# A change to a kernel

A Trainium2 kernel in Tile. Each change is traced through the code before it is run; then its result is given, and at the end why.

## The inputs

From the reference program:

~~~python
kernel_name = 'mk_decoder_postln_d4_seqx_r8_d5ea24'
~~~

The reference program's inputs, by name, type and shape:

~~~text
x: float32 [32, 64, 128]
ctx_1024: float32 [32, 64, 128]
mask_1x1xSxS2_bk0: bool [1, 1, 64, 64]
mask_Bx1x1xS2_ik0: int32 [32, 1, 1, 64]
mask_1x1xSxS2_ik0: int32 [1, 1, 64, 64]
L0_attn_wq: float32 [128, 128]
L0_attn_bq: float32 [128]
L0_attn_wk: float32 [128, 128]
L0_attn_bk: float32 [128]
L0_attn_wv: float32 [128, 128]
L0_attn_bv: float32 [128]
L0_attn_wo: float32 [128, 128]
L0_attn_bo: float32 [128]
L0_xattn_Wq_c: float32 [128, 128]
L0_xattn_bq_c: float32 [128]
L0_xattn_Wk_s: float32 [128, 128]
L0_xattn_bk_s: float32 [128]
L0_xattn_Wv_s: float32 [128, 128]
L0_xattn_bv_s: float32 [128]
L0_xattn_Wq_s: float32 [128, 128]
L0_xattn_bq_s: float32 [128]
L0_xattn_Wk_c: float32 [128, 128]
L0_xattn_bk_c: float32 [128]
L0_xattn_Wv_c: float32 [128, 128]
L0_xattn_bv_c: float32 [128]
L0_xattn_Wg: float32 [128, 256]
L0_xattn_bg: float32 [128]
L0_ffn_wqkv: float32 [2, 128, 1536]
L0_ffn_q_scale: float32 [2, 64]
L0_ffn_k_scale: float32 [2, 64]
L0_ffn_wo: float32 [2, 512, 128]
L0_ffn_ln_g: float32 [2, 128]
L0_ffn_ln_b: float32 [2, 128]
L0_ffn_w1: float32 [2, 128, 682]
L0_ffn_b1: float32 [2, 682]
L0_ffn_w2: float32 [2, 341, 128]
L0_ffn_b2: float32 [2, 128]
L1_attn_wq: float32 [1024, 128]
L1_attn_w_kv_down: float32 [64, 128]
L1_attn_w_k_up: float32 [1024, 64]
L1_attn_w_v_up: float32 [1024, 64]
L1_attn_wo: float32 [128, 1024]
L1_xattn_Wq: float32 [128, 128]
L1_xattn_Wk: float32 [128, 128]
L1_xattn_Wv: float32 [128, 128]
L1_xattn_Wo: float32 [128, 128]
L1_xattn_bo: float32 [128]
L1_ffn_Wr: float32 [8, 128]
L1_ffn_br: float32 [8]
L1_ffn_W1: float32 [8, 512, 128]
L1_ffn_b1: float32 [8, 512]
L1_ffn_W2: float32 [8, 128, 512]
L1_ffn_b2: float32 [8, 128]
L2_attn_Wq: float32 [128, 128]
L2_attn_bq: float32 [128]
L2_attn_Wk: float32 [128, 128]
L2_attn_bk: float32 [128]
L2_attn_Wv: float32 [128, 128]
L2_attn_bv: float32 [128]
L2_attn_Wo: float32 [128, 128]
L2_attn_bo: float32 [128]
L2_xattn_Wq: float32 [128, 128]
L2_xattn_bq: float32 [128]
L2_xattn_Wk: float32 [128, 128]
L2_xattn_bk: float32 [128]
L2_xattn_Wv: float32 [128, 128]
L2_xattn_bv: float32 [128]
L2_xattn_Wo: float32 [128, 128]
L2_xattn_bo: float32 [128]
L2_ffn_gate_w: float32 [128, 8]
L2_ffn_gate_b: float32 [8]
L2_ffn_w1: float32 [8, 128, 512]
L2_ffn_b1: float32 [8, 512]
L2_ffn_w2: float32 [8, 512, 128]
L2_ffn_b2: float32 [8, 128]
L3_attn_Wq: float32 [128, 128]
L3_attn_bq: float32 [128]
L3_attn_Wk: float32 [128, 128]
L3_attn_bk: float32 [128]
L3_attn_Wv: float32 [128, 128]
L3_attn_bv: float32 [128]
L3_attn_Wo: float32 [128, 128]
L3_attn_bo: float32 [128]
L3_attn_token_positions: int32 [256]
L3_xattn_Wq: float32 [128, 128]
L3_xattn_bq: float32 [128]
L3_xattn_Wk: float32 [128, 128]
L3_xattn_bk: float32 [128]
L3_xattn_Wv: float32 [128, 128]
L3_xattn_bv: float32 [128]
L3_ffn_kernel: bfloat16 [128, 128]
L3_ffn_input_scale: float32 [1]
L3_ffn_kernel_scale: float32 [1]
L3_ffn_bias: bfloat16 [128]
~~~

## The kernel

This version passes the check below. Parts that the changes do not touch are left out, as marked.

~~~python
import math
from contextlib import ExitStack
import ml_dtypes
import numpy as np
import concourse.bass as bass
import concourse.tile as tile
from concourse import mybir
from concourse._compat import with_exitstack
F32 = mybir.dt.float32
BF16 = mybir.dt.bfloat16
I32 = mybir.dt.int32
U8 = mybir.dt.uint8
U32 = mybir.dt.uint32
AF = mybir.ActivationFunctionType
ALU = mybir.AluOpType
AX = mybir.AxisListType
P = 128
B, S, D = 32, 64, 128
NT = B * S
NBLK = 4
TB = NT // NBLK
BPB = B // NBLK
TPB = TB // P
# ... lines 24 to 34 left out
def _constants():
# ... lines 36 to 73 left out
    base = (half + f(0.4 * 64)) / f(1.4 * 64)
# ... lines 75 to 95 left out
        self.rows, self.n, self.at, self.pieces = rows, 0, {}, []
# ... lines 97 to 99 left out
        self.at[name] = (self.n, a.shape[1], a.shape[0])
# ... lines 101 to 107 left out
def _packs(i):
# ... lines 109 to 116 left out
    first = ("ident", "ident2", "causal", "head4", "r0")
    late = ("first", "base1", "base2", "less1", "last2", "token", "rank8", "tri")
# ... lines 119 to 188 left out
    at = {n: pk.at for n, pk in packs.items()}
# ... lines 190 to 215 left out
def bc(ap, axis, n):
    ap = ap.unsqueeze(axis)
    shape = list(ap.shape)
    shape[axis] = n
    return ap.to_broadcast(shape)
class Steps:
    def __init__(self):
        self.work, self.fixed = {}, []
    def at(self, step, place, f):
        self.work.setdefault((step, place), []).append(f)
# ... lines 226 to 236 left out
class Decoder:
    def __init__(self, ctx, tc, ins, at, out):
        self.tc, self.nc, self.ins, self.at, self.out = tc, tc.nc, ins, at, out
        pool = lambda name, **k: ctx.enter_context(tc.tile_pool(name=name, bufs=1, **k))
        self.keep, self.work = pool("keep"), None
# ... lines 242 to 250 left out
    def sb(self, shape, tag, bufs, dt=F32):
        return self.work.tile(shape, dt, tag=tag, name=tag, bufs=bufs)
    def q2(self, shape, name, dt=F32):
        return self.work.tile(shape, dt, tag="q2", name=name, bufs=self.NQ[0])
    def q4(self, shape, name, dt=F32):
        return self.work.tile(shape, dt, tag="q4", name=name, bufs=self.NQ[1])
    def const(self, shape, name, dt=F32, bufs=1):
        return self.keep.tile(shape, dt, tag=name, name=name, bufs=bufs)
    def once(self, shape, name, dt=F32):
# ... lines 260 to 268 left out
        tag, bufs = self.ROTATING.get(name, ("w_" + name, 1))
# ... lines 270 to 280 left out
    def tt(self, out, a, b, op, eng=None):
        (eng or self.nc.vector).tensor_tensor(out=out, in0=a, in1=b, op=op)
    def setup(self):
# ... lines 284 to 330 left out
        for n in range(2):
            v = self.const([P, BPB, 8, 2, 9], f"v8_{n}")
            self.set_ones(v, nc.gpsimd)
            self.v8.append(v)
    def set_ones(self, v, eng):
        first = eng.memset(v, 0.0)
        eng.memset(v[0:64, :, :, 0, 8:9], 1.0)
        eng.memset(v[64:128, :, :, 1, 8:9], 1.0)
        return first.ins
    def clear(self, sp, first):
# ... lines 341 to 346 left out
        def part(dst, o, n, m, d):
            v = dst[o : o + P * n * m, :].rearrange("(p n m) d -> p n m d", n=n, m=m)
            i = self.nc.sync.dma_start(v, bc(zero[0][:, 0:m, 0:d], 1, n))
            self.cleared.append(i.ins)
        sp.at(first, 7, start)
        parts = [(self.sorted_x, i * P * 15, 5, 3, XR) for i in range(9)]
        parts += [(self.chosen_x, 0, 5, 1, XR), (self.token_y[1], 0, 16, 1, D)]
        for i, p in enumerate(parts):
            sp.at(first + 1 + 2 * i, 7, lambda p=p: part(*p))
    def ready_for(self, function, behind):
# ... lines 357 to 370 stand in the diff
            nc.vector.bn_aggr(mv[:, t, :], st[:, t, :])
        r = self.rstd(mv[:, :, 1], TPB)
        x = self.const([P, TPB, D], "x", bufs=6)
        for t in range(TPB):
            nc.vector.tensor_scalar(
                x[:, t, :], z[:, t, :], mv[:, t, 0:1], r[:, t : t + 1], ALU.subtract, ALU.mult
            )
        if last:
# ... lines 379 to 387 left out
    def residual(self, x, row):
        r = self.q2([P, TPB, D], "resid")
        self.tt(r, x, bc(row, 1, TPB), ALU.add, self.nc.gpsimd)
        return r
    def norm(self, blk, z, pool=True, number=False, part=(0, TPB)):
        self.normed(blk, z, self.moments(blk, z, number, part), pool, part)
    def moments(self, blk, z, number=False, part=(0, TPB)):
# ... lines 395 to 401 stand in the diff
            nc.vector.bn_aggr(mv[:, t, :], st[:, t, :])
        r = self.rstd(mv[:, 0:n, 1], n)
        if t0 == 0:
            full = self.xfull[blk] = self.const([P, TPB, XR], "x", bufs=5)
            self.xt[blk], self.xT[blk] = full[:, :, 0:D], None
            if number:
                nc.gpsimd.tensor_copy(
                    full.bitcast(I32)[:, :, D:], bc(self.tokens[:, blk * TPB : (blk + 1) * TPB], 2, XR - D)
                )
        return mv, r
    def normed(self, blk, z, moments, pool=True, part=(0, TPB)):
        nc = self.nc
        (t0, n), (mv, r) = part, moments
        x = self.xt[blk]
        half = n // 2 if pool == "both" else 0
        if half or pool is None or pool:
            eng = nc.gpsimd if pool and not half else nc.vector
            for t in range(half, n):
                eng.tensor_scalar(
                    x[:, t0 + t, :], z[:, t0 + t, :], mv[:, t, 0:1], r[:, t : t + 1], ALU.subtract, ALU.mult
                )
        if half or pool is False:
            nb = self.negated(moments, n)
            for t in range(half or n):
                nc.scalar.activation(
                    x[:, t0 + t, :], z[:, t0 + t, :], AF.Identity, bias=nb[:, t : t + 1], scale=r[:, t : t + 1]
                )
    def negated(self, moments, n):
        mv, r = moments
        nb = self.sb([P, TPB], "nb", 3)
        self.nc.vector.scalar_tensor_tensor(nb[:, 0:n], mv[:, 0:n, 0], -1.0, r[:, 0:n], ALU.mult, ALU.mult)
# ... lines 433 to 436 left out
    def turn_x(self, blk, part=(0, TPB)):
        t0, n = part
# ... lines 439 to 445 left out
        t0, n = part
# ... lines 447 to 454 left out
    def attn8_prep(self, blk, w, src, rope, scale, setup, quick):
# ... lines 456 to 463 left out
        def turned(wname, bname, x, tab, o):
# ... lines 465 to 503 left out
        def values(v):
            x = src(blk)
            p3 = self.ps8("G", "vps").rearrange("p (b h d) -> p b h d", h=8, d=8)
            wv = w["wv"].rearrange("p (h u d) -> p h u d", u=2, d=8)
            for b in range(BPB):
                for u in range(2):
                    self.mm(p3[64 * u : 64 * u + 64, b], x[:, b * S : (b + 1) * S], wv[:, :, u, :])
            for u in range(2):
                r = slice(64 * u, 64 * u + 64)
                nc.scalar.copy(v[r, :, :, u, 0:8], p3[r])
        return got, (k_part, q_part, v_part), keys, values
    def attn8_scores(self, blk, pp, gg, prep, mask):
        nc = self.nc
        qT, kx = prep["q"], prep["k"]
        ps = self.ps8("S", "s8")
        kind, m = mask[0], mask[0] and getattr(self, mask[1])
        for h in range(2):
# ... lines 521 to 523 left out
            if kind == "all":
                self.mm(o.rearrange("p (h k) -> p h k", k=S), self.identb, bc(m, 1, 8), True, False)
            elif kind == "batch":
                n = blk * 4 + 2 * pp
                self.mm(o4, self.identb, bc(m[:, n : n + 2, :], 2, 4), True, False)
            elif kind == "heads":
                o2 = o.rearrange("p (n c) -> p n c", n=2)
                self.mm(o2, self.ident2, bc(m[:, g * 256 : (g + 1) * 256], 1, 2), True, False)
                low = m[0:64, 1024 + g * 256 : 1024 + (g + 1) * 256].rearrange("p (h k) -> p h k", k=S)[:, 0:4:2, :]
                self.mm(o4[:, :, 0:4:2, :], self.ident2[0:64, :], bc(low, 1, 2), False, False)
        for i in range(2):
            for j in range(2):
                for h in range(2):
                    r = slice(64 * gg + 32 * h, 64 * gg + 32 * h + 32)
                    for b2 in range(2):
# ... lines 539 to 541 left out
                        self.mm(o, qT[r, t], kx[j][r, :, t], kind is None, kind is None or (i == 1 and j == 1))
        s3 = ps.rearrange("p (h k) -> p h k", k=S)
        mx = self.sb([P, 16], "mx8", 4)
        nc.vector.tensor_reduce(mx, s3, AX.X, ALU.max)
        pr = self.q4([P, 16, S], "p8")
        self.tt(pr, s3, bc(mx, 2, S), ALU.subtract)
        return pr
    def attn8_turn(self, pr):
        flat = pr.rearrange("p h k -> p (h k)")
        out = []
        for h in range(2):
# ... lines 553 to 556 left out
            o = self.q2([P, 4, P], "pT")
            self.nc.scalar.copy(o, ps)
            out.append(o)
        return out
    def attn8(self, sp, base, name, src=None, rope=None, scale=1.0, row=None, mask=(None, None), has_out=True, split=False, number=False, turned=None, ahead=None, held=False):
# ... lines 562 to 568 stand in the diff
            if has_out and "bv" in w:
                ps = self.ps8("G", "bvps")
                self.mm(ps[:, 0:D], w["bv"].to_broadcast([P, P]), w["wo"])
                setup["row"] = self.sb([P, D], "borow", 2)
                self.tt(setup["row"], ps[:, 0:D], row, ALU.add)
            if rope is None and "bq" in w:
                setup["bqs"] = self.sb([P, 1], "bqs", 2)
                nc.vector.tensor_scalar(setup["bqs"], w["bq"], scale, None, ALU.mult)
        def prepare(blk, i):
            if i == 0 and blk not in prep:
                prep[blk] = self.attn8_prep(blk, setup["w"], src, rope, scale, setup, quick and blk == 0)
            prep[blk][1][i]()
        def early(blk, i):
            n = BPB * 8 * 2 * 9
            at = blk * (n + TB)
            if i == 0:
                prep[blk] = self.attn8_prep(blk, self.w[name], src, None, scale, setup, False)
                v = prep[blk][0]["v"] = self.big[:, at : at + n].rearrange("p (b h u d) -> p b h u d", h=8, u=2, d=9)
                self.after(self.set_ones(v, nc.vector if blk % 2 else nc.gpsimd), [self.summed])
                return
            got, _, keys, values = prep[blk]
# ... lines 590 to 592 left out
            else:
                values(got["v"])
        def score(n):
            m, gg = divmod(n, 2)
            blk, pp = divmod(m, 2)
            prs[n] = self.attn8_scores(blk, pp, gg, prep[blk][0], mask)
        def exps(n):
            nc.scalar.activation(prs[n], prs[n], AF.Exp)
        def turn_p(n):
            pTs[n] = self.attn8_turn(prs.pop(n))
        def values(n):
            m, gg = divmod(n, 2)
            blk, pp = divmod(m, 2)
            if gg == 0:
                os_[m] = self.ps8("G", "o8")
            o, v = os_[m], prep[blk][0]["v"]
            for i in range(2):
                for h in range(2):
                    for j in range(2):
                        hp = 4 * gg + 2 * h + j
                        c = i * 144 + hp * 18
                        for b2 in range(2):
                            self.mm(
                                o[64 * b2 : 64 * b2 + 64, c : c + 18],
                                pTs[n][h][:, 2 * i + j, 64 * b2 : 64 * b2 + 64],
                                v[:, 4 * pp + 2 * i + b2, hp].rearrange("p u d -> p (u d)"),
                            )
            pTs.pop(n)
            if gg:
                normal(m)
        def normal(m):
            o3 = os_.pop(m)[:, 0:288].rearrange("p (n h d) -> p n h d", n=2, d=9)
            rec = self.sb([P, 2, 16], "rec", 3)
            nc.vector.reciprocal(rec, o3[:, :, :, 8])
            a = self.sb([P, 2, D], "a256", 3)
            self.tt(a.rearrange("p n (h d) -> p n h d", d=8), o3[:, :, :, 0:8], bc(rec, 3, 8), ALU.mult)
            os_[m] = a
        def turn_a(m):
            ps = self.ps8("G", "aT")
            a = os_.pop(m)
            for i in range(2):
                nc.tensor.transpose(ps[:, i * P : (i + 1) * P], a[:, i, :], self.ident)
            aT = self.sb([P, 2, P], "aT", 2)
            nc.scalar.copy(aT, ps[:, 0:256].rearrange("p (n q) -> p n q", q=P))
            os_[m] = aT
        def resid(blk):
            rs[blk] = self.xt[blk] if setup["row"] is None else self.residual(self.xt[blk], setup["row"])
        def out(m):
            blk, i = divmod(m, 2)
            if i == 0:
                zs[blk] = self.q2([P, TPB, D], "z")
            z, x = (t[:, 2 * i : 2 * i + 2, :] for t in (zs[blk], rs[blk]))
            if has_out:
                ps = self.ps8("G", "y8")
                aT = os_.pop(m)
                for j in range(2):
                    self.mm(ps[:, j * D : (j + 1) * D], aT[:, j, :], setup["w"]["wo"])
                self.tt(z, ps[:, 0:256].rearrange("p (t d) -> p t d", d=D), x, ALU.add)
            else:
                self.tt(z, os_.pop(m), x, ALU.add, nc.vector if halved(blk) else nc.gpsimd)
        def halved(blk):
            return split and blk == NBLK - 1
        def turn(blk, part):
            if turned is None:
                self.turn_x(blk, part)
            else:
                turned(blk, part)
# ... lines 660 to 668 stand in the diff
            for i in range(3):
                for blk in range(m):
                    sp.at(step, place + 0.1 * i, lambda blk=blk, i=i: early(blk, i))
        for blk in range(NBLK):
            for i in range(3):
# ... lines 674 to 696 stand in the diff
        st, cols = [{} for _ in range(NBLK)], {}
        def start():
            w = self.w[name]
            for n, b, f in (("hbg", "bg", 0.5), ("bqc", "bqc", s), ("bqs", "bqs", s)):
                cols[n] = self.once([P, 1], "c_" + n)
                nc.vector.tensor_scalar(cols[n], w[b], f, None, ALU.mult)
# ... lines 703 to 713 left out
        def values(blk):
            w = self.w[name]
            xT, cT = self.xT[blk], self.ctxT[blk]
            v = st[blk]["v"] = self.q4([P, BPB, D], "vx")
            for h in range(2):
                ps = self.ps8("G", "vps")
                for j in range(4):
                    t = slice((4 * h + j) * S, (4 * h + j + 1) * S)
                    self.mm(ps[0:64, j * D : (j + 1) * D], cT[:, t], w["wvs"])
                    self.mm(ps[64:128, j * D : (j + 1) * D], xT[:, t], w["wvc"])
                nc.scalar.copy(v[:, 4 * h : 4 * h + 4, :], ps.rearrange("p (b d) -> p b d", d=D))
        def score(blk):
# ... lines 726 to 728 left out
            for n in range(4):
                for u, (q, k) in enumerate((("qc", "ks"), ("qs", "kc"))):
# ... lines 731 to 734 left out
            mx = self.sb([P, 8], "mx8", 4)
            nc.vector.tensor_reduce(mx, s3, AX.X, ALU.max)
            p = st[blk]["p"] = self.q2([P, 8, S], "px")
            self.tt(p, s3, bc(mx, 2, S), ALU.subtract)
            nc.scalar.activation(p, p, AF.Exp)
            sm = self.sb([P, 8], "rec", 3)
            nc.vector.tensor_reduce(sm, p, AX.X, ALU.add)
            nc.vector.reciprocal(sm, sm)
            self.tt(p, p, bc(sm, 2, S), ALU.mult, nc.gpsimd)
# ... lines 744 to 756 left out
        def gate(blk):
# ... lines 758 to 776 left out
        for blk in range(NBLK):
# ... lines 778 to 798 left out
    def scores64(self, qT, kT, nh):
# ... lines 800 to 812 left out
        mx = self.sb([P, 2, nh], "mx8", 4)
# ... lines 814 to 851 left out
    def tiles64(self, sp, first, n, project, twist, turn, nh, wo, done):
        st = {}
# ... lines 854 to 870 left out
        def values(i):
            pTs, v = st[i]
            st[i] = self.values64(pTs, v)
        def out(i):
            oT = st.pop(i)
            if i % 2 == 0:
                ys[i // 2] = self.ps8("G", "y64")
            y = ys[i // 2][:, (i % 2) * D : (i % 2 + 1) * D]
            w = wo(i)
            for m in range(nh):
                self.mm(y, oT[m // 4][:, m % 4, :], w[:, m * D : (m + 1) * D], m == 0, m == nh - 1)
            if i % 2:
                done(i, ys.pop(i // 2)[:, 0:256].rearrange("p (t d) -> p t d", d=D))
# ... lines 884 to 889 left out
    def local_transformer(self, sp, base, names):
        nc = self.nc
        cur, tabs = {}, []
        def tables():
# ... lines 894 to 911 left out
        def where(i):
            return i // 16, (i // 4) % NBLK, i % 4
        def project(i):
# ... lines 915 to 929 left out
            rn = self.sb([P, 16], "rn", 3)
            nc.vector.tensor_reduce(rn, sq, AX.X, ALU.add)
# ... lines 932 to 934 left out
        def twist(i, t):
# ... lines 936 to 939 left out
            self.tt(t1, t1, bc(rn, 2, 64), ALU.mult, nc.gpsimd)
            return t1
        def turn(t1):
            qk = []
            for c in range(2):
                d = self.q2([P, 4, P], f"qk{c}")
                self.turned64(t1[:, 8 * c : 8 * c + 8, :], d)
                qk.append([d])
            return qk
# ... lines 949 to 955 left out
        def normed(l, blk):
            x1 = x1s[l, blk]
            xs = self.q2([P, TPB, D], "xs")
            sh = self.ps8("G", "shps")[:, 0:256].rearrange("p (t d) -> p t d", d=64)
            self.mm(sh, self.c["shift"], x1[:, :, 64:128])
# ... lines 961 to 967 stand in the diff
            r = self.rstd(mv[:, :, 1], TPB)
            for t in range(TPB):
                nc.vector.tensor_scalar(
                    xs[:, t, :], xs[:, t, :], mv[:, t, 0:1], r[:, t : t + 1], ALU.subtract, ALU.mult
                )
            ff[l, blk] = xs
# ... lines 974 to 982 left out
        def hidden(l, blk):
            w, hT = self.w[names[l]], ff[l, blk]
            hs = []
            for j, (o, n) in enumerate(HCH):
# ... lines 987 to 991 left out
                nc.vector.scalar_tensor_tensor(ge[:n], ap[:n], w[f"b1a_{j}"], ge[:n], ALU.add, ALU.mult)
                hs.append(ge)
            ff[l, blk] = hs
        def second(l, blk):
            w, hs = self.w[names[l]], ff.pop((l, blk))
            x1 = x1s.pop((l, blk))
# ... lines 998 to 1001 left out
            for t in range(TPB):
                for j, (o, n) in enumerate(HCH):
# ... lines 1004 to 1008 left out
            else:
                self.norm(blk, x2, pool=False)
        sp.at(base - 1, 6, tables)
        self.tiles64(sp, base, 32, project, twist, turn, 4, lambda i: self.w[names[i // 16]]["wo"], done)
        for l in range(2):
            for blk in range(NBLK):
                n = base + 16 * l + 4 * blk
# ... lines 1016 to 1019 left out
    def latent_attn(self, sp, base, name):
        nc = self.nc
        tab = self.c["r1"].rearrange("p (c s d) -> p c s d", c=2, d=64)
        lats, zs = {}, {}
# ... lines 1024 to 1028 left out
        def project(i):
# ... lines 1030 to 1035 left out
            for c in range(2):
# ... lines 1037 to 1044 left out
                qk.append(self.rope64(ps, full(tab[:, c, 0, :]), full(tab[:, c, 1, :])))
# ... lines 1046 to 1055 left out
        def turn(qk):
            out = []
            for c in range(2):
                d = [self.q2([P, 4, P], f"qk{c}") for _ in range(2)]
                for h in range(2):
                    self.turned64(qk[c][:, 8 * h : 8 * h + 8, :], d[h])
                out.append(d)
            return out
        def done(i, y):
            blk, t = divmod(i, TPB)
            if t == 1:
                zs[blk] = self.q2([P, TPB, D], "z")
            r = slice(t - 1, t + 1)
            self.tt(zs[blk][:, r, :], y, self.xt[blk][:, r, :], ALU.add)
            if t == TPB - 1:
                self.norm(blk, zs.pop(blk), pool=False)
        self.tiles64(sp, base, 16, project, lambda i, t: t, turn, 8, lambda i: self.w[name]["wo"], done)
        for blk in range(NBLK):
            sp.at(base + 4 * blk - 1, 7, lambda blk=blk: latent(blk))
            sp.at(base + 4 * blk + 9, 3, lambda blk=blk: self.turn_x(blk))
    def compared(self, lg, gated):
        n = lg.shape[1]
        mx = self.sb([P, TPB], "rmx", 4)[:, 0:n]
        self.nc.vector.tensor_reduce(mx, lg, AX.X, ALU.max)
        if gated:
# ... lines 1081 to 1087 stand in the diff
            sm = self.sb([P, TPB], "rmx", 4)[:, 0:n]
            nc.vector.tensor_reduce(sm, lg, AX.X, ALU.add)
            nc.vector.reciprocal(sm, sm)
# ... lines 1091 to 1099 stand in the diff
    def tally(self, st, t0, n, base):
        before = st["before", t0] = self.sb([P, TPB + 1, 8], "before", 3)
        last = st.get("sum", base)
        self.nc.gpsimd.tensor_copy(before[:, 0, :], last)
        for t in range(n):
            self.tt(before[:, t + 1, :], last, st["oh"][:, t0 + t, :], ALU.add)
            last = before[:, t + 1, :]
        st["sum"] = last
    def rank(self, st, t0, n):
        ps = self.ps8("G", "inc")[:, 0 : n * NEXP]
        oh = st["oh"][:, t0 : t0 + n, :]
        self.mm(ps, self.c["tri"], oh.rearrange("p t e -> p (t e)"), True, False)
        self.mm(ps, self.ones, st["before", t0][:, 0:n, :].rearrange("p t e -> p (t e)"), False, True)
        return ps.rearrange("p (t e) -> p t e", e=8)
    def rows_of(self, st, t0, n, pos):
# ... lines 1115 to 1124 stand in the diff
        ).ins
        for d in done:
            self.tc.declare_no_dep(i, d, reason="rows of different tokens")
        self.after(i, behind)
        done.append(i)
# ... lines 1130 to 1135 left out
    def routed(self, sp, st, ready, wr, br, base, rows, dst, bound, gated):
        def logits(t0, i):
            if i == 0:
                st["lg", t0] = self.sb([P, TPB, 8], "lg", 3)
            blk, t = divmod(t0 + i, TPB)
            ps = self.ps8("G", "rps")[:, 0:16].rearrange("p (t e) -> p t e", e=8)
            for j in range(2):
                self.mm(ps[:, j, :], self.xT[blk][:, (t + j) * P : (t + j + 1) * P], wr)
            self.tt(st["lg", t0][:, i : i + 2, :], ps, bc(br, 1, 2), ALU.add)
        def compare(t0, n):
            st["mx", t0] = self.compared(st["lg", t0][:, 0:n, :], gated)
        def choose(t0, n):
            if t0 == 0:
# ... lines 1149 to 1156 stand in the diff
                dst, self.xfull[blk][:, i, :], st["at", t0][:, t : t + 1], st["done"], self.cleared, bound
# ... lines 1158 to 1178 stand in the diff
    def sorted_experts(self, sp, name, ready, fetched, tiles, back):
        nc = self.nc
        k = dict(done=[], y=[])
        wts, xg, st, ys, z = {}, {}, {}, {}, {}
# ... lines 1183 to 1188 left out
        def rows(t0, n):
            self.rows_of(k, t0, n, self.rank(k, t0, n))
        def tables():
# ... lines 1192 to 1200 left out
            for i, n in enumerate((1, 2, 4)):
# ... lines 1202 to 1206 left out
            self.tt(past, bc(cur, 1, NTL), bc(self.c["first"], 2, 8), ALU.is_le)
            table = k["table"] = self.once([P, 2, NTL], "tiles", I32)
            jump = self.once([P, 8], "jump")
            nc.vector.tensor_scalar(jump, size, -1.0, float(NT), ALU.mult, ALU.add)
            moved = self.q2([P, NTL, 8], "moved")
            self.tt(moved, past, bc(jump, 1, NTL), ALU.mult)
            rows = self.once([P, NTL], "tile_rows")
            nc.vector.tensor_reduce(rows, moved, AX.X, ALU.add)
            self.tt(table[:, 1, :], rows, self.c["first"], ALU.add)
            ex = self.once([P, NTL], "tile_expert")
            nc.vector.tensor_reduce(ex, past, AX.X, ALU.add)
            nc.vector.tensor_scalar(table[:, 0, :], ex, float(NEXP - 1), float(EROW), ALU.min, ALU.mult)
            for j in range(NTL):
                if j % 3 == 0:
                    xg[j // 3] = self.q2([P, 3, XR], "xsorted")
                row = number(1, j, SORTED - P, mybir.EngineType.SP)
# ... lines 1223 to 1225 left out
        def number(i, j, most, engine):
# ... lines 1227 to 1238 left out
        def turn(j):
            ps = self.ps8("G", "xsT")
            nc.tensor.transpose(ps[:, 0:P], xg[j // 3][:, j % 3, 0:D], self.ident)
            xT = self.sb([P, P], "xsT", 3)
            nc.scalar.copy(xT, ps[:, 0:P])
            st[j] = xT
# ... lines 1245 to 1257 left out
        def second(j):
            h, (_, w2) = st.pop(j), wts.pop(j)
# ... lines 1260 to 1266 left out
            at = xg[j // 3].bitcast(U32)[:, j % 3, D : D + 1]
            self.scatter(self.token_y[0], y, at, k["y"], [], NT - 1)
            weights(j + AHEAD)
        def tile_(j):
            if j == 0:
                turn(0)
                turn(1)
            if j + 2 < NTL:
                turn(j + 2)
            hidden(j)
            if j:
                second(j - 1)
            if j == NTL - 1:
                second(j)
# ... lines 1281 to 1283 left out
        def added(b):
            self.tt(z[b], z[b], self.xt[b], ALU.add)
            if b:
                k["moments", b] = self.moments(b, z[b])
            else:
                self.norm(b, z.pop(b), "both")
        def negated(b):
            k["nb", b] = self.negated(k["moments", b], TPB)
        def ended(b):
            self.scaled(self.xt[b], z.pop(b), k.pop(("moments", b))[1], k.pop(("nb", b)), TPB)
        self.routed(
# ... lines 1295 to 1301 stand in the diff
        for b in range(NBLK):
            if b:
                sp.at(*back[b][0], lambda b=b: rows_back(b))
            sp.at(*back[b][1], lambda b=b: added(b))
# ... lines 1306 to 1309 left out
    def capacity_experts(self, sp, name, ready, fetched, tiles, back):
        nc = self.nc
        k = dict(done=[], y=[])
        xg, st, ys, z = {}, {}, {}, {}
# ... lines 1314 to 1321 left out
        def rows(t0, n):
            ps = self.rank(k, t0, n)
            over = self.sb([P, TPB, 8], "over", 2)[:, 0:n, :]
            self.tt(over, ps, bc(self.c["last2"], 1, n), ALU.is_gt)
            pos = self.sb([P, TPB, 8], "pos", 2)[:, 0:n, :]
            nc.vector.scalar_tensor_tensor(pos, over, 65536.0, ps, ALU.mult, ALU.add)
            self.rows_of(k, t0, n, pos)
        def loads():
            self.ready_for(AF.Gelu_apprx_tanh, k["gate"][:, NTT - 1 : NTT])
            v = self.chosen_x.rearrange("(e p) d -> p e d", p=CAP)
            for g in range(0, NEXP, 3):
                n = min(3, NEXP - g)
                xg[g // 3] = self.q2([P, 3, XR], "chosen")
                self.load_after(xg[g // 3][0:CAP, 0:n, :], v[:, g : g + n, :], k["done"])
        def turn(e):
            ps = self.ps8("G", "xsT")
            nc.tensor.transpose(ps[:, 0:CAP], xg[e // 3][0:CAP, e % 3, 0:D], self.ident[0:CAP, 0:CAP])
            st[e] = self.sb([P, P], "xsT", 3)[:, 0:CAP]
            nc.scalar.copy(st[e], ps[:, 0:CAP])
        def hidden(e):
# ... lines 1342 to 1345 left out
            self.tt(h, hp, bc(self.w[name]["b1"][:, 4 * e : 4 * e + 4], 2, CAP), ALU.add)
            nc.scalar.activation(h, h, AF.Gelu_apprx_tanh)
            st[e] = h
        def second(e):
            h, w = st.pop(e), wts[e]
# ... lines 1351 to 1359 left out
            at = xg[e // 3].bitcast(U32)[0:CAP, e % 3, D : D + 1]
            self.scatter(self.token_y[1], y, at, k["y"], self.cleared, NT - 1)
        def tile_(e):
            if e == 0:
                turn(0)
                turn(1)
            if e + 2 < NEXP:
                turn(e + 2)
            hidden(e)
            if e:
                second(e - 1)
            if e == NEXP - 1:
                second(e)
# ... lines 1373 to 1375 left out
        def added(b):
            for t in range(TPB):
                n = b * TPB + t
                nc.vector.scalar_tensor_tensor(
                    z[b][:, t, :], z[b][:, t, :], k["gate"][:, n : n + 1], self.xt[b][:, t, :], ALU.mult, ALU.add
                )
            if b:
                k["moments", b] = self.moments(b, z[b])
            else:
                self.norm(b, z.pop(b), "both")
        def negated(b):
            k["nb", b] = self.negated(k["moments", b], TPB)
        def ended(b):
            self.scaled(self.xt[b], z.pop(b), k.pop(("moments", b))[1], k.pop(("nb", b)), TPB)
        self.routed(
            sp, k, ready, self.w[name]["wr"], self.rows["l2f_br"], "base2", rows, self.chosen_x, NS - 1, True
# ... lines 1392 to 1398 stand in the diff
        for b in range(NBLK):
            if b:
                sp.at(*back[b][0], lambda b=b: rows_back(b))
            sp.at(*back[b][1], lambda b=b: added(b))
# ... lines 1403 to 1406 left out
    def masks(self):
# ... lines 1408 to 1412 left out
        nc.vector.tensor_scalar(self.mask1, m8, 0.0, MASKED, ALU.is_equal, ALU.mult)
# ... lines 1414 to 1417 left out
        nc.vector.tensor_scalar(sub, s32, 0.0, MASKED, ALU.is_equal, ALU.mult)
# ... lines 1419 to 1423 left out
        nc.vector.tensor_scalar(self.mask3, p32, 0.0, MASKED, ALU.is_equal, ALU.mult)
        self.tt(self.mask3, self.mask3, bc(sub, 1, B // 2), ALU.min)
    def high(self, dst, v):
        self.nc.vector.tensor_scalar(dst.bitcast(I32), v.bitcast(I32), -4096, None, ALU.bitwise_and)
    def scale_parts(self, s):
        nc = self.nc
        p = self.sb([P, 4], "sparts", 2)
        nc.vector.reciprocal(p[:, 0:1], s)
        nc.vector.tensor_scalar(p[:, 1:2], p[:, 0:1], -1.0, None, ALU.mult)
# ... lines 1433 to 1435 left out
    def rounding(self, dst, x, h, p, n):
        nc = self.nc
        e, m = (self.q2([P, n], name) for name in ("qe", "em"))
        def remainder():
            nc.vector.scalar_tensor_tensor(e, h, p[:, 2:3], x, ALU.mult, ALU.subtract)
            nc.vector.scalar_tensor_tensor(e, h, p[:, 3:4], e, ALU.mult, ALU.add)
        def quotient():
            nc.vector.scalar_tensor_tensor(e, e, p[:, 1:2], h, ALU.mult, ALU.add)
# ... lines 1444 to 1451 left out
    def fp8_linear(self, sp, base, prepared):
        nc = self.nc
        k, parts, xq, ybs, zs, ms = {}, {}, {}, {}, {}, {}
# ... lines 1455 to 1468 left out
        def kernel():
            for f in self.rounding(k["q"], k.pop("kin"), k.pop("h"), k.pop("by"), D):
# ... lines 1471 to 1477 left out
        def step(t0):
            parts[t0].pop(0)()
        def product(t0, n):
            blk, t = divmod(t0, TPB)
            y = self.ps8("G", "y2")[:, 0 : n * P]
            q = xq.pop(t0)
# ... lines 1484 to 1488 left out
        def summed(t0, n):
            blk, t = divmod(t0, TPB)
            yb = ybs.pop(t0)
            self.tt(yb, yb, bc(k["bias"], 1, n), ALU.add)
            if t == 0:
                zs[blk] = self.q2([P, TPB, D], "z")
            self.tt(
                zs[blk][:, t : t + n, :], yb, self.xt[blk][:, t : t + n, :], ALU.add, nc.gpsimd if n == TPB else nc.vector
            )
        def moments(t0, n):
            blk, t = divmod(t0, TPB)
            ms[t0] = self.last_moments(zs[blk][:, t : t + n, :], n)
        def negated(t0, n):
            if n == TPB:
                ms[t0] += (self.negated(ms[t0], n),)
        def ended(t0, n):
            blk, t = divmod(t0, TPB)
            x = self.q2([P, TPB, D], "last")[:, 0:n, :]
            z, (mv, r, *nb) = zs[blk][:, t : t + n, :], ms.pop(t0)
            if nb:
                self.scaled(x, z, r, nb[0], n)
            else:
                for i in range(n):
                    nc.vector.tensor_scalar(
                        x[:, i, :], z[:, i, :], mv[:, i, 0:1], r[:, i : i + 1], ALU.subtract, ALU.mult
# ... lines 1514 to 1532 stand in the diff
            for place, f in zip(at, fs):
                sp.at(*place, f)
        return start
# ... lines 1536 to 1542 stand in the diff
            nc.vector.bn_aggr(mv[:, t, :], st[:, t, :])
        return mv, self.rstd(mv[:, 0:n, 1], n)
@with_exitstack
def decoder_kernel(ctx: ExitStack, tc: tile.TileContext, ins, at, out):
    k = Decoder(ctx, tc, ins, at, out)
    k.setup()
# ... lines 1549 to 1551 left out
    late = lambda sp, step, name: sp.at(step, 0, lambda: k.w.update({name: k.load_pack(name)}))
    sp = Steps()
# ... lines 1554 to 1557 left out
    late(sp, 14, "l2x")
    n = 14 + 9
    k.local_transformer(sp, n, ("l0f0", "l0f1"))
    late(sp, n + 9, "l0f1")
    k.latent_attn(sp, n + 32, "l1a")
    late(sp, n + 28, "l1a")
    n = n + 48
    k.attn8(sp, n, "l1x", c, scale=s8, row=rows["l1x_bo"], mask=("all", "mask1"), split=True, number=True)
    ready, n = n + 8, n + 21
    tiles = [(n, 0.1 + 0.1 * j) for j in range(NTL)]
    n = n + 4
    back = [
        (None, (n - 4, 3.5), (n - 4, 3.6)), ((n - 4, 3.7), (n - 1, 5), (n + 1, 2.5)),
# ... lines 1571 to 1577 stand in the diff
    k.attn8(sp, n + 16, "l2x", c, scale=s8, row=rows["l2x_bo"], split=True, number=True, ahead=ahead)
    late(sp, n + 12, "l3a")
    late(sp, n + 28, "l3x")
    n = n + 16
    ready, n = n + 8, n + 21
    tiles = [(n, 0.1 + 0.1 * j) for j in range(NEXP)]
    n = n + 4
    back = [
        (None, (n - 4, 3.5), (n - 4, 3.6)), ((n - 4, 3.7), (n - 1, 5), (n + 1, 2.5)),
        ((n + 1, 4.5), (n + 3, 6), (n + 5, 3.5)), ((n + 5, 4.5), (n + 7, 6), (n + 9, 3.5)),
# ... lines 1588 to 1597 stand in the diff
    with (
        tc.tile_pool(name="work", bufs=1) as k.work,
        tc.tile_pool(name="psum", bufs=1, space=bass.MemoryType.PSUM) as k.psum,
        tc.manual_schedule(engines={mybir.EngineType.PE}),
    ):
        sp.run(lambda: tc.manual_schedule(engines={mybir.EngineType.DVE, mybir.EngineType.Activation}))
def kernel(**inputs):
    import concourse.bacc as bacc
    from concourse.bass_utils import run_bass_kernel_spmd
    arrays, at = _host(inputs)
    nc = bacc.Bacc("TRN2", target_bir_lowering=False, num_devices=1)
    ins = {
        n: nc.dram_tensor(f"in_{n}_dram", a.shape, mybir.dt.from_np(a.dtype), kind="ExternalInput").ap()
# ... lines 1611 to 1617 left out
~~~

## The check

Each version is built for the chip and then run in the instruction-level simulator with its race detector on. The run must end, and the outputs must be finite and agree with the reference within bounds. A version can fail by a data race, a semaphore race, a deadlock, NaN or inf, wrong values, a read of memory that it has not written, or a refusal by the build. The simulator fills memory that was never written with NaN and refuses most reads of bytes that still belong to an earlier tile. Tile gives a tile its slot at its first write; tiles of one tag take their slots in the order in which the code first writes them, while other ready work may be reordered; a deadlock over slots is found when the kernel is built. The race detector takes semaphore waits and drains, with what follows from them, as order. Queue order serves between TensorE's matmuls and transposes, except in the row-tile case below; on another engine it does not order a compute instruction's write after an earlier compute instruction's read, whatever the distance. It also counts as data races, when nothing orders them, two engines on one PSUM bank and 32-partition quadrant, reads included; two matmuls from different row tiles of one tiling mode into one bank and quadrant; and two Pool instructions in which different Q7 cores both read or both write the same 16 partitions, the cores being counted from each operand's start partition. A wait on an engine's compute instruction covers its earlier compute instructions. Most reads of SBUF or PSUM bytes last written under another tensor's name are refused, padding included.

## Change 1, to the kernel above

~~~diff
--- before.py
+++ after.py
@@ -357,14 +357,14 @@
         self.nc.scalar.activation(self.sb([P, 1], "unused", 2), behind, function, scale=0.0)
     def rstd(self, var, n):
         nc = self.nc
-        r = self.sb([P, TPB], "rstd", 4)
+        r = self.sb([P, TPB], "rstd", 5)
         nc.gpsimd.tensor_scalar(r[:, :n], var, EPS, None, ALU.add)
         self.tt(r[:, :n], r[:, :n], self.nhalf[:, :n], ALU.pow, nc.gpsimd)
         return r
     def layernorm(self, z, last=False):
         nc = self.nc
         st = self.sb([P, TPB, 6], "bnst", 3)
-        mv = self.sb([P, TPB, 2], "bnmv", 3)
+        mv = self.sb([P, TPB, 2], "bnmv", 5)
         for t in range(TPB):
             nc.vector.bn_stats(st[:, t, :], z[:, t, :])
         for t in range(TPB):
@@ -395,7 +395,7 @@
         nc = self.nc
         t0, n = part
         st = self.sb([P, TPB, 6], "bnst", 3)
-        mv = self.sb([P, TPB, 2], "bnmv", 3)
+        mv = self.sb([P, TPB, 2], "bnmv", 5)
         for t in range(n):
             nc.vector.bn_stats(st[:, t, :], z[:, t0 + t, :])
         for t in range(n):
@@ -562,7 +562,7 @@
         nc = self.nc
         quick = src is None
         src = src or (lambda b: self.xT[b])
-        setup, prep, prs, pTs, os_, zs, rs = {}, {}, {}, {}, {}, {}, {}
+        setup, prep, prs, pTs, os_, zs, rs, ms = {}, {}, {}, {}, {}, {}, {}, {}
         def start():
             w = setup["w"] = self.w[name]
             setup["row"] = row
@@ -660,9 +660,17 @@
         def normal_x(m):
             blk, i = divmod(m, 2)
             if halved(blk):
-                self.norm(blk, zs[blk], None, number, (2 * i, 2))
+                ms[i] = self.moments(blk, zs[blk], number, (2 * i, 2))
+            elif i == 1 and split and blk == NBLK - 2 and not has_out:
+                ms["last"] = self.moments(blk, zs[blk], number)
+                self.normed(blk, zs[blk], ms["last"], True, (0, 2))
             elif i == 1:
                 self.norm(blk, zs.pop(blk), True, number)
+        def normal_rest(i):
+            self.normed(NBLK - 1, zs[NBLK - 1], ms.pop(i), None, (2 * i, 2))
+        def last_rest():
+            mv, r = ms.pop("last")
+            self.normed(NBLK - 2, zs.pop(NBLK - 2), (mv[:, 2:4], r[:, 2:4]), None, (2, 2))
         sp.at(base - 4, 2.4 if held else 3, start)
         if ahead:
             step, place, m = ahead
@@ -674,23 +682,32 @@
                 n = base + 4 * blk - 4
                 at = (n + 1 + (i + 1) // 2, 4 + i % 2 / 2) if held and blk else (n + i, 4)
                 sp.at(*at, lambda blk=blk, i=i: prepare(blk, i))
-            sp.at(base + 4 * blk + 2, 5.5, lambda blk=blk: resid(blk))
+            sp.at(base + 4 * blk + (1 if split and not has_out else 2), 5.5, lambda blk=blk: resid(blk))
             if halved(blk):
-                sp.at(base + 17, 5.5, lambda blk=blk: turn(blk, (0, 2)))
-                second = (base + 20, 6) if turned is None else (base + 18, 3.2)
-                sp.at(*second, lambda blk=blk: turn(blk, (2, 2)))
+                sp.at(*((base + 16, 6.5) if turned is None else (base + 16, 5.8)), lambda blk=blk: turn(blk, (0, 2)))
+                sp.at(*((base + 17, 6.5) if turned is None else (base + 17, 2.1)), lambda blk=blk: turn(blk, (2, 2)))
+                sp.at(*((base + 16, 6.4) if turned is None else (base + 16, 5.3)), lambda: normal_rest(0))
+                sp.at(*((base + 17, 6.4) if turned is None else (base + 17, 2)), lambda: normal_rest(1))
             else:
-                sp.at(base + 4 * blk + 8, 6, lambda blk=blk: turn(blk, (0, TPB)))
+                at = (base + 4 * blk + 8, 6) if has_out or blk < NBLK - 2 else (base + 16, 4.1)
+                sp.at(*at, lambda blk=blk: turn(blk, (0, TPB)))
+        if split and not has_out:
+            sp.at(base + 15, 0.4, last_rest)
         for n in range(4 * NBLK):
             sp.at(base + n, 0, lambda n=n: score(n))
             sp.at(base + n, 6.5 if held or ahead else 0.01, lambda n=n: exps(n))
-            sp.at(base + n + 2, 2, lambda n=n: turn_p(n))
-            sp.at(base + n + 2, 5, lambda n=n: values(n))
+            end = split and n == 4 * NBLK - 1
+            sp.at(*((base + n + 1, 4) if end else (base + n + 2, 2)), lambda n=n: turn_p(n))
+            sp.at(*((base + n + 1, 6.1 if has_out else 5.6) if end else (base + n + 2, 5)), lambda n=n: values(n))
         for m in range(2 * NBLK):
+            end = split and m == 2 * NBLK - 1
+            n = base + 2 * m + 4
             if has_out:
-                sp.at(base + 2 * m + 4, 1, lambda m=m: turn_a(m))
-            sp.at(base + 2 * m + 4, 3, lambda m=m: out(m))
-            sp.at(base + 2 * m + 4, 3.01 if has_out or halved(m // 2) else 5.5, lambda m=m: normal_x(m))
+                sp.at(*((n - 1, 0.5) if end else (n, 1)), lambda m=m: turn_a(m))
+            soon = split and not has_out and m == 2 * NBLK - 3
+            sp.at(*((n - 1, 1 if has_out else 0.1) if end else (n, 0.2 if soon else 3)), lambda m=m: out(m))
+            late = 3.01 if has_out or halved(m // 2) else 0.3 if soon else 5.5
+            sp.at(*((n - 1, 1.01 if has_out else 0.2) if end else (n, late)), lambda m=m: normal_x(m))
     def gated_xattn(self, sp, base, name):
         nc = self.nc
         s = 1.0 / math.sqrt(D)
@@ -961,7 +978,7 @@
             nc.scalar.copy(xs[:, :, 0:64], x1[:, :, 0:64])
             nc.scalar.copy(xs[:, :, 64:128], sh)
             st = self.sb([P, TPB, 6], "bnst", 3)
-            mv = self.sb([P, TPB, 2], "bnmv", 3)
+            mv = self.sb([P, TPB, 2], "bnmv", 5)
             for t in range(TPB):
                 nc.vector.bn_stats(st[:, t, :], xs[:, t, :])
                 nc.vector.bn_aggr(mv[:, t, :], st[:, t, :])
@@ -1081,7 +1098,7 @@
             self.tt(lg, lg, bc(mx, 2, 8), ALU.subtract)
             self.nc.scalar.activation(lg, lg, AF.Exp)
         return mx
-    def route(self, lg, mx, oh, gate=None):
+    def route(self, lg, mx, gate=None):
         nc = self.nc
         n = lg.shape[1]
         if gate is not None:
@@ -1091,9 +1108,12 @@
             self.tt(lg, lg, bc(sm, 2, 8), ALU.mult)
             mx = gate
             nc.vector.tensor_reduce(mx, lg, AX.X, ALU.max)
+        self.tt(lg, lg, bc(mx, 2, 8), ALU.is_equal)
+        self.tt(lg, lg, bc(self.c["rank8"], 1, n), ALU.mult)
+    def first_of(self, lg, oh):
+        nc = self.nc
+        n = lg.shape[1]
         rank = bc(self.c["rank8"], 1, n)
-        self.tt(lg, lg, bc(mx, 2, 8), ALU.is_equal)
-        self.tt(lg, lg, rank, ALU.mult)
         rk = self.sb([P, TPB], "rmx", 4)[:, 0:n]
         nc.vector.tensor_reduce(rk, lg, AX.X, ALU.max)
         self.tt(oh, rank, bc(rk, 2, 8), ALU.is_equal)
@@ -1115,10 +1135,9 @@
         nc = self.nc
         own = self.sb([P, TPB, 8], "own", 2)[:, 0:n, :]
         self.tt(own, pos, st["oh"][:, t0 : t0 + n, :], ALU.mult)
-        slot = self.sb([P, TPB], "slot_f", 2)[:, 0:n]
-        nc.vector.tensor_reduce(slot, own, AX.X, ALU.add)
-        at = st["at", t0] = self.sb([P, TPB], "slot", 4, U32)
-        nc.vector.tensor_copy(at[:, 0:n], slot)
+        slot = st["slot", t0] = self.sb([P, TPB], "slot_f", 2)
+        nc.vector.tensor_reduce(slot[:, 0:n], own, AX.X, ALU.add)
+        st["at", t0] = self.sb([P, TPB], "slot", 4, U32)
     def scatter(self, dst, src, at, done, behind, bound):
         i = self.nc.gpsimd.indirect_dma_start(
             dst, bass.IndirectOffsetOnAxis(at, 0), src, None, bounds_check=bound, oob_is_err=False
@@ -1149,8 +1168,13 @@
                 st["oh"] = self.once([P, NTT, 8], "oh_all")
                 st["gate"] = self.once([P, NTT], "gate_all")
             t = slice(t0, t0 + n)
-            self.route(st.pop(("lg", t0))[:, 0:n, :], st.pop(("mx", t0)), st["oh"][:, t, :], st["gate"][:, t] if gated else None)
+            self.route(st["lg", t0][:, 0:n, :], st.pop(("mx", t0)), st["gate"][:, t] if gated else None)
+        def chosen(t0, n):
+            self.first_of(st.pop(("lg", t0))[:, 0:n, :], st["oh"][:, t0 : t0 + n, :])
             self.tally(st, t0, n, self.c[base])
+        def places(t0, t):
+            nc = self.nc
+            nc.vector.tensor_copy(st["at", t0][:, t : t + 1], st["slot", t0][:, t : t + 1])
         def scatter(t0, t):
             blk, i = divmod(t0 + t, TPB)
             self.scatter(
@@ -1158,21 +1182,21 @@
             )
         n = ready
         pieces = [
-            (0, 4, (n + 1, 1.5), (n + 1, 4.5), (n + 1, 5.6), (n + 3 + gated, 1.5), [(n + 3 + gated + t // 2, 2.5 + t % 2 * 3) for t in range(4)]),
-            (4, 4, (n + 5, 1.5), (n + 5, 4.5), (n + 5, 5.6), (n + 7 + gated, 1.5), [(n + 7 + gated + t // 2, 2.5 + t % 2 * 3) for t in range(4)]),
-            (8, 4, (n + 9, 1.5), (n + 9, 4.5), (n + 9, 5.6), (n + 10, 3.3), [(n + 10, 3.4)] * 4),
-            (12, 2, (n + 10, 0.5), None, (n + 10, 0.6), (n + 10, 3.6), [(n + 10, 3.7)] * 2),
-            (14, 2, (n + 12, 7), None, (n + 12, 7.1), (n + 12, 8), [(n + 12, 8)] * 2),
+            (0, 4, [(n + 1, 1.5), (n + 1, 4.5)], (n + 1, 5.6), (n + 2, 5.6), (n + 3, 5.6), (n + 4, 1.5), [(n + 4 + t // 2, 2.5 + t % 2 * 3) for t in range(4)]),
+            (4, 4, [(n + 5, 1.5), (n + 5, 4.5)], (n + 5, 5.6), (n + 6, 5.6), (n + 7, 5.6), (n + 8, 3.5), [(n + 8, 3.6), (n + 8, 5.5), (n + 8, 6.3), (n + 8, 6.9)]),
+            (8, 4, [(n + 9, 1.1), (n + 9, 1.2)], (n + 9, 1.3), (n + 9, 4.1), (n + 9, 4.2), (n + 9, 4.3), [(n + 9, 4.4)] * 4),
+            (12, 2, [(n + 9, 4)], (n + 9, 4.05), (n + 9, 6), (n + 9, 6.1), (n + 9, 6.2), [(n + 9, 6.3)] * 2),
+            (14, 2, [(n + 9, 7)], (n + 9, 7.1), (n + 9, 7.2), (n + 9, 7.3), (n + 9, 7.4), [(n + 9, 7.5)] * 2),
         ]
-        for t0, m, first, second, chosen, ranked, scattered in pieces:
-            sp.at(*first, lambda t0=t0: logits(t0, 0))
-            if second:
-                sp.at(*second, lambda t0=t0: logits(t0, 2))
-            sp.at(*chosen, lambda t0=t0, m=m: compare(t0, m))
-            late = 2 * (gated and t0 < 2 * TPB)
-            sp.at(chosen[0] + late, 0.5 if late else chosen[1], lambda t0=t0, m=m: choose(t0, m))
+        for t0, m, logit, compared, first, second, ranked, scattered in pieces:
+            for i, at in enumerate(logit):
+                sp.at(*at, lambda t0=t0, i=i: logits(t0, 2 * i))
+            sp.at(*compared, lambda t0=t0, m=m: compare(t0, m))
+            sp.at(*first, lambda t0=t0, m=m: choose(t0, m))
+            sp.at(*second, lambda t0=t0, m=m: chosen(t0, m))
             sp.at(*ranked, lambda t0=t0, m=m: rows(t0, m))
             for t, at in enumerate(scattered):
+                sp.at(*at, lambda t0=t0, t=t: places(t0, t))
                 sp.at(*at, lambda t0=t0, t=t: scatter(t0, t))
     def token_rows(self, i, b):
         return self.token_y[i][b * TB : (b + 1) * TB, :].rearrange("(t p) d -> p t d", p=P)
@@ -1295,7 +1319,7 @@
             sp, k, ready, self.w[name]["wr"], self.rows["l1f_br"], "base1", rows, self.sorted_x, None, False
         )
         sp.at(*fetched, fetch)
-        sp.at(ready + 12, 8.1, tables)
+        sp.at(ready + 9, 8.1, tables)
         for j, at in enumerate(tiles):
             sp.at(*at, lambda j=j: tile_(j))
         sp.at(tiles[-1][0], tiles[-1][1] + 0.05, lambda: rows_back(0))
@@ -1392,7 +1416,7 @@
         )
         for step, place, experts in fetched:
             sp.at(step, place, lambda experts=experts: fetch(experts))
-        sp.at(ready + 12, 8.1, loads)
+        sp.at(ready + 9, 8.1, loads)
         for e, at in enumerate(tiles):
             sp.at(*at, lambda e=e: tile_(e))
         sp.at(tiles[-1][0], tiles[-1][1] + 0.05, lambda: rows_back(0))
@@ -1514,19 +1538,15 @@
                     )
             nc.sync.dma_start(o[:, t0 : t0 + n, :], x)
         sp.at(*prepared, weights)
-        sp.at(prepared[0], prepared[1] + 0.5, kernel)
-        pieces = []
-        for b in range(NBLK - 2):
-            s = base + 4 * b
-            end = [(s + 5, 0.5), (s + 7, 0.6), (s + 8, 0.5), (s + 8, 6.4)]
-            if b:
-                end = [(s + 5, 3.32), (s + 5, 3.33), (s + 5, 3.34), (s + 5, 3.35)]
-            pieces.append((4 * b, 4, [(s + i, 1.6) for i in range(4)] + [(s + 4, 4.5)] + end))
-        s = base + 8
-        pieces.append((8, 4, [(s, 1.6 + 0.01 * i) for i in range(4)] + [(s, 5.6), (s, 5.7), (s + 1, 3.3), (s + 1, 3.31), (s + 1, 3.31)]))
-        s = base + 9
-        pieces.append((12, 2, [(s, 3.1 + 0.01 * i) for i in range(4)] + [(s, 3.4), (s, 3.41), (s, 3.7), (s, 3.71), (s, 3.71)]))
-        pieces.append((14, 2, [(s, 3.5 + 0.01 * i) for i in range(4)] + [(s, 3.6), (s, 3.61), (s, 3.8), (s, 3.81), (s, 3.81)]))
+        sp.at(prepared[0] + 2, prepared[1], kernel)
+        s = base - 9
+        pieces = [
+            (0, 4, [(s + 9 + i, 1.6) for i in range(4)] + [(s + 13, 4.5), (s + 14, 5.8), (s + 16, 5.5), (s + 17, 0.3), (s + 17, 0.31)]),
+            (4, 4, [(s + 13, 1.6), (s + 14, 1.6), (s + 16, 3.1), (s + 16, 5.4), (s + 16, 5.9), (s + 17, 3.25), (s + 17, 5.6), (s + 17, 5.65), (s + 17, 6.0)]),
+            (8, 4, [(s + 17, 1), (s + 17, 4), (s + 17, 4.1), (s + 17, 4.2), (s + 17, 4.3), (s + 17, 5.4), (s + 17, 5.5), (s + 17, 6), (s + 17, 6.1)]),
+            (12, 2, [(s + 17, 3 + 0.01 * i) for i in range(4)] + [(s + 17, 3.05), (s + 17, 4.4), (s + 17, 4.5), (s + 17, 5.7), (s + 17, 5.7)]),
+            (14, 2, [(s + 17, 3.1 + 0.01 * i) for i in range(4)] + [(s + 17, 3.2), (s + 17, 5.1), (s + 17, 5.2), (s + 17, 5.8), (s + 17, 5.8)]),
+        ]
         for t0, n, at in pieces:
             fs = [lambda t0=t0: step(t0)] * 4
             fs += [lambda f=f, t0=t0, n=n: f(t0, n) for f in (product, summed, moments, negated, ended)]
@@ -1536,7 +1556,7 @@
     def last_moments(self, z, n):
         nc = self.nc
         st = self.sb([P, TPB, 6], "bnst", 3)
-        mv = self.sb([P, TPB, 2], "bnmv", 3)
+        mv = self.sb([P, TPB, 2], "bnmv", 5)
         for t in range(n):
             nc.vector.bn_stats(st[:, t, :], z[:, t, :])
         for t in range(n):
@@ -1571,7 +1591,6 @@
         ((n + 1, 4.5), (n + 3, 6), (n + 5, 3.5)), ((n + 5, 4.5), (n + 7, 6), (n + 9, 3.5)),
     ]
     k.sorted_experts(sp, "l1f", ready, (n - 16, 7), tiles, back)
-    prepared = (n - 4, 0.15)
     sp.fixed.append((n - 1, n + 33))
     k.attn8(sp, n, "l2a", scale=s8, row=rows["l2a_bo"], mask=("heads", "alibi"), held=True)
     ahead = (n - 4, 2.6, 3)
@@ -1588,10 +1607,10 @@
     ]
     fetched = [(n - 14, 7, (5, 6, 7)), (n - 14, 7.1, (0, 1)), (n - 12, 7, (2, 3, 4))]
     k.capacity_experts(sp, "l2f", ready, fetched, tiles, back)
-    sp.fixed.append((n - 1, n + 33))
+    sp.fixed.append((n - 1, n + 60))
     k.attn8(sp, n, "l3a", rope=k.c["r3"], row=rows["l3a_bo"], mask=("all", "causal"), held=True)
     ahead = (n - 4, 2.6, 4)
-    turned = k.fp8_linear(sp, n + 16 + 9, prepared)
+    turned = k.fp8_linear(sp, n + 16 + 9, (19, 7.5))
     k.attn8(
         sp, n + 16, "l3x", c, scale=s8, row=rows["l3x_bv"], mask=("batch", "mask3"), has_out=False, split=True, turned=turned, ahead=ahead
     )
~~~

### Trace

1. The diff in order.
- `rstd` goes to 5 buffers, and `bnmv` from 3 to 5 at four sites.
- `attn8` gains `ms`, `normal_rest` and `last_rest`, and its tail is moved earlier.
- `route` is split into `route` and `first_of`. `rows_of` keeps `slot_f` alive, and `places` writes tag `slot`.
- The `routed` table is retimed, and `tables` and `loads` go to `ready + 9`.
- The `fp8_linear` table is retimed, and its weights and kernel move to steps 19 and 21.
- The second `sp.fixed` range is longer.

2. Tag sites. `bnmv` appears in `layernorm`, `moments`, the local `normed` and `last_moments`, and all four now say 5. `rstd` has one site. The growth is three slots of 32 bytes per partition (an `rstd` tile of 16 bytes is padded to 32).

3. Does the last score pair still meet its data? With `split`, n = 15 has its score at base+15, and exps at 0.01 or 6.5 of that step. `turn_p(15)` is at (base+16, 4) and `values(15)` at 5.6 or 6.1. `values(14)` runs at (base+16, 5) and creates `os_[7]` because gg is 0. `values(15)` has gg = 1 and calls `normal(7)`. `turn_p(14)` is at (base+16, 2). Every dictionary entry exists before it is used.

4. Block 3 when `has_out` is true. m = 6: `out` at (base+16, 3), and moments at 3.01 fill `ms[0]`. `normal_rest(0)` is at 6.4 and the turn at 6.5. m = 7: `turn_a` at (base+17, 0.5), `out` at 1, moments at 1.01, `normal_rest(1)` at 6.4 and the turn at 6.5. `moments` with t0 = 2 allocates no new `full`, so both halves write one x tile. `out(7)` reads `rs[3]`, captured by `resid` before `self.xt[3]` was replaced.

5. Block 2 when `has_out` is false. `soon` is m = 5. `values(11)` is at (base+13, 5), `out(5)` at (base+14, 0.2) and moments at 0.3. `out(4)` at (base+12, 3) wrote columns 0 and 1 of z. The first `normed` covers t = 0, 1 on Pool from SBUF operands, which is legal. `last_rest` passes `mv[:, 2:4]`, shape [128, 2, 2], and `r[:, 2:4]`. Inside, t = 0, 1 pick original columns 2, 3 while t0 + t gives 2, 3 of z and x, so the indices match. `pool` is None, which selects Vector. Its turn at (base+16, 4.1) comes after (base+15, 0.4). `zs.pop(2)` happens once.

6. Block 3 of the same call: moments 0 at (base+16, 3.01), normalized at 5.3, turned at 5.8. `out(7)` is at (base+17, 0.1), moments 0.2, rest 2 and turn 2.1. `resid(3)` at base+13 precedes `out(6)`.

7. Are the logits read before their transposed x? `ready` is base+8. Piece 0 starts at base+9 against a turn at (base+8, 6); piece 4 at base+13 against (base+12, 6). Piece 8 is at (base+17, 1.1) against (base+16, 6). Piece 12 is at (base+17, 4) against (base+16, 6.5). Piece 14 is at (base+17, 7) against (base+17, 6.5). Each turn comes first.

8. The split routing. `route` ends with `lg` = (lg == mx) * rank8. `first_of` takes the maximum and compares rank with it, so the arithmetic is the former one. Choose and chosen times are 5.6 in successive steps for pieces 0 and 4, 4.1/4.2 for 8, 6/6.1 for 12, and 7.2/7.3 for 14. The tally chain is thus 0, 4, 8, 12, 14, and each `rows` follows its tally. `oh_all` is made at `choose(0, ...)`.

9. Slots in routing. At most two `lg` tiles live together, against 3 buffers. `rmx`: piece 12's mx lives at most from 4.05 to 6, while piece 8 adds at most its own mx, sm and rk, within 4. The fourth `before` waits for piece 0's rank and piece 4's copy and first add, all earlier.

10. Who writes `slot` now? `places` copies column t from `slot_f` into U32, and `scatter` reads exactly that column. Both are put under one key in the order `places`, `scatter` for each t, even with `[..] * 4`. `slot_f` columns up to m come from the reduction; pieces 12 and 14 use only t = 0, 1. Later columns do not overlap an earlier indirect DMA's index column. The fifth `slot` tile reuses the first one's slot, whose scatters are past. The data dependence from Vector to the DMA is a tile dependence and gets its wait.

11. Names. The loop variable `compared` does not hide `self.compared`, and `chosen` is no longer a loop variable, so the lambda finds the function. `tables` and `loads` at (base+17, 8.1) follow the last scatter at 7.5, so `k["done"]` is complete.

12. fp8 rows have nine places each, matching nine functions. s is the base of l3x. Piece 0: steps from base+9 to base+12, product (13, 4.5), summed (14, 5.8), moments (16, 5.5), ended (17, 0.31). Piece 4: product (16, 5.9), ended (17, 6.0). Piece 8: steps from (17, 1) after its turn, product 4.3, ended 6.1. Piece 12: steps at 3, summed 4.4 creates `zs[3]`. Piece 14: steps 3.1 after turn 2.1, summed 5.1. Each list is ascending.

13. fp8 statistics: moments at 4.5, 5.2, 5.5 and 5.6, with ends at 5.7, 5.8, 6.1 and 6.0. Four live together, against 5 buffers; three would have stalled the fixed Vector order. Only two `nb` tiles overlap, against 3.

14. Could q2 close a cycle? Near base+16 it holds two pT pairs, the residual, the attention z, the fp8 z and a rounding pair. `NQ` and part of the rounding are left out, so the total cannot be formed; no printed line shows it exceeded.

15. Weights at (19, 7.5), kernel at (21, 7.5). Their load source and the tags of `kin`, `h` and `q` are left out. `weights` precedes `kernel`, as `k.pop("kin")` needs. Whether a shared tag is held from step 21 to the end cannot be told from the printed lines.

16. Fixing Vector and Scalar order to n+60 removes reordering, but the listed places already put producers before consumers. PSUM `o8` of m = 7 now lives a shorter time, from 5 to 5.6 or 6.1.

17. No fault was met. The riskiest new access is the scatter's index column, closed by `places` queued directly before it under the same key. The remaining doubt is slot pressure in q2 and the early fp8 preparation. The forecast is a pass.

Verdict before the run: it passes the check (chance of passing: 77 in 100).

### Result

The version passed the check. It also gave the right result on a Trainium2 chip.

## Why change 1 passed

A near version deadlocked:

~~~text
DeadlockException: Deadlock detected!
Tile bnmv_16566 (needed by I-16571, InstBNStatsAggregate from kernel.py::1562) is waiting for a slot of tag 'bnmv' (without tag= or offset=, a tile's tag is its name) of pool 'work' (bufs=3); all of that tag's slots are held by bnmv_16530, bnmv_16541, bnmv_16553.
If the tiles on a line above must be live at the same time, raise bufs= for their tag or give some of them another tag.
  line 1632, in kernel: with tile.TileContext(nc) as tc:
~~~

From that version to this one (the hunks that bear on the fault; 4 others are left out):

~~~diff
--- before.py
+++ after.py
@@ -365,5 +365,5 @@
         nc = self.nc
         st = self.sb([P, TPB, 6], "bnst", 3)
-        mv = self.sb([P, TPB, 2], "bnmv", 3)
+        mv = self.sb([P, TPB, 2], "bnmv", 5)
         for t in range(TPB):
             nc.vector.bn_stats(st[:, t, :], z[:, t, :])
@@ -396,5 +396,5 @@
         t0, n = part
         st = self.sb([P, TPB, 6], "bnst", 3)
-        mv = self.sb([P, TPB, 2], "bnmv", 3)
+        mv = self.sb([P, TPB, 2], "bnmv", 5)
         for t in range(n):
             nc.vector.bn_stats(st[:, t, :], z[:, t0 + t, :])
@@ -978,5 +979,5 @@
             nc.scalar.copy(xs[:, :, 64:128], sh)
             st = self.sb([P, TPB, 6], "bnst", 3)
-            mv = self.sb([P, TPB, 2], "bnmv", 3)
+            mv = self.sb([P, TPB, 2], "bnmv", 5)
             for t in range(TPB):
                 nc.vector.bn_stats(st[:, t, :], xs[:, t, :])
@@ -1556,5 +1557,5 @@
         nc = self.nc
         st = self.sb([P, TPB, 6], "bnst", 3)
-        mv = self.sb([P, TPB, 2], "bnmv", 3)
+        mv = self.sb([P, TPB, 2], "bnmv", 5)
         for t in range(n):
             nc.vector.bn_stats(st[:, t, :], z[:, t, :])
~~~

The easiest place to break is the end of `fp8_linear`, where Vector runs in the fixed written order. With `s = base - 9`, moments fall in step s + 17 at 4.5 (piece 12), 5.2 (14), 5.5 (8) and 5.6 (4). The last reads of those `mv` tiles come later: `ended` at 5.7 and 5.8 for the two-tile pieces, `negated` at 5.65 for piece 4 and at 6 for piece 8. At 5.6 four `bnmv` tiles must live at once. `mv = self.sb([P, TPB, 2], "bnmv", 5)` holds them.

The near version has 3. Its message names `bnmv_16566`, needed by an `InstBNStatsAggregate`, with all three slots held by `bnmv_16530`, `bnmv_16541` and `bnmv_16553`. These are likely pieces 4, then 12, 14 and 8. The instruction that frees a slot, piece 12's `tensor_scalar` at 5.7, stands behind the waiting aggregate on Vector, so neither can go. The deciding rule is in the message (slots per tag) and in the code's `manual_schedule` order. Piece 0's `negated` at 0.3, the last read of its `mv`, precedes 4.5, so by the printed places it adds no fifth tile. `rstd` peaks at four, which its old count of 4 also covers; 5 or 4 alone is not run.

The trace in hindsight. The forecast was right. Step 13 decided it: four statistics tiles live together, and three would stall the fixed Vector order; the near message confirms that. Recounting the moments, ends, routing places and slot counts agrees. Steps 14 and 15 rested on left-out lines (`NQ`, the rounding and weight loads); the pass settles that neither q2 pressure nor the early preparation breaks this version in the check. The separate chip run also gave the right result.

To carry over. When work is retimed under a fixed engine order, list each rotating tag's first write and last read across all callers, and compare the peak number alive with its `bufs`.
